# A change to a kernel

A Trainium2 kernel in raw Bass. Each change is traced through the code before it is run; then its result is given, and at the end why.

## The inputs

From the reference program:

~~~python
kernel_name = 'mk_conv_seq_d2_conv_nchw512_r2_78c13a'
~~~

The reference program's inputs, by name, type and shape:

~~~text
x: float32 [2, 256, 32, 32]
L0_conv_bn1_g: float32 [256]
L0_conv_bn1_b: float32 [256]
L0_conv_bn2_g: float32 [256]
L0_conv_bn2_b: float32 [256]
L0_conv_qw: float32 [8, 32, 32]
L0_conv_kw: float32 [8, 32, 32]
L0_conv_vw: float32 [8, 32, 32]
L0_conv_out_w: float32 [256, 256]
L0_conv_out_b: float32 [256]
L0_conv_off_dw_w: float32 [32, 1, 6, 6]
L0_conv_off_dw_b: float32 [32]
L0_conv_off_pw_w: float32 [2, 32]
L0_conv_cpb_w1: float32 [2, 64]
L0_conv_cpb_b1: float32 [64]
L0_conv_cpb_w2: float32 [64, 64]
L0_conv_cpb_b2: float32 [64]
L0_conv_cpb_w3: float32 [64, 1]
L0_conv_cpb_b3: float32 [1]
L0_conv_mlp_w1: float32 [1024, 256]
L0_conv_mlp_b1: float32 [1024]
L0_conv_mlp_w2: float32 [256, 1024]
L0_conv_mlp_b2: float32 [256]
L1_conv_W_qkv: float32 [256, 768]
L1_conv_b_qkv: float32 [768]
L1_conv_W_out: float32 [256, 256]
L1_conv_b_out: float32 [256]
~~~

## The kernel

This version passes the check below. Parts that the changes do not touch are left out, as marked.

~~~python
import concourse.bass as bass
from concourse import mybir
from contextlib import ExitStack
import numpy as np
P = 128
B, C, H, W = 2, 256, 32, 32
N = H * W
CT = C // P
T = B * CT
NH, D = 8, 32
G = B * NH
HP = P // D
KD = 8
J = KD * KD
FT = 4 * C // P
TAPS, STRIDE = 6, 4
PADW, PADR = W + 2, 36
CH = 64
HALF = N // 2
NK = N // P
BN_INV = 1.0 / float(np.sqrt(np.float32(1.0 + 1e-5)))
SCALE = D ** -0.5
CHUNKS, STEPS = 8, 64
PARTS_S = [0, 0, 1, 1, 0, 2]
PARTS_W = [0, 1, 0, 1, 2, 0]
NR = len(PARTS_S)
ROWS = 4 * NR + 3
RING = 4
AHEAD2 = 3
AHEAD1 = AHEAD2 + RING
LOG_MAX = 1.5
Q_STACK, K_STACK = [0, 0, 1, 1], [0, 1, 0, 1]
PSCALE = 2.0 ** 12
UNITS = 2 * NK
VEC = {}
# ... lines 36 to 41 left out
NVEC = _at
def build(nc, d, out):
    fp32, bf16, fp16, fp32r = mybir.dt.float32, mybir.dt.bfloat16, mybir.dt.float16, mybir.dt.float32r
    i32 = mybir.dt.int32
    ALU, ACT, AX = mybir.AluOpType, mybir.ActivationFunctionType, mybir.AxisListType
    ctx = ExitStack()
    with ctx:
        def sb(name, shape, dt=fp32):
            return ctx.enter_context(nc.sbuf_tensor(name, shape, dt))
        def sem(name):
            return ctx.enter_context(nc.semaphore(name))
        def dram(name, shape, dt):
            return nc.dram_tensor(name, shape, dt, kind="Internal").ap()
        grid_d = dram("grid_d", [2 * G, J], fp32)
        s_d = dram("s_d", [3, 2, G, J * W], bf16)
# ... lines 57 to 60 left out
        ident = sb("ident", [P, P])
        gridj = sb("gridj", [2 * G, J])
        gridq = sb("gridq", [2 * G, W])
        X = sb("X", [P, T, N])
        XN = sb("XN", [P, T, N])
        qpad = sb("qpad", [P, T * PADR + 4, PADW])
        qw = sb("qw", [P, CT, P])
# ... lines 68 to 71 left out
        m2 = sb("m2", [P, FT, C])
# ... lines 73 to 88 left out
        w2bd = sb("w2bd", [P, P])
        w2T = sb("w2T", [P, P])
        w2h, w2l = sb("w2h", [P, P], fp32r), sb("w2l", [P, P], fp32r)
        w3s = sb("w3s", [P, 2 * P], bf16)
        cs = sb("cs", [P, 12])
        sx = sb("sx", [P, G + 1, CHUNKS, W], bf16)
        sy = sb("sy", [P, G + 1, CHUNKS, W], bf16)
        BT = sb("BT", [P, G, HALF])
# ... lines 97 to 101 left out
        gb = m1[:, :, :]
# ... lines 103 to 107 left out
        smax, ssum, srec = ([sb(f"{n}{i}", [P, NK]) for i in range(2)] for n in ("smax", "ssum", "srec"))
        pos = BT[0:2 * G, 0:4, :].rearrange("p a b -> p (a b)")
        pp = BT[0:2 * G, 4:8, :].rearrange("p a b -> p (a b)")
        pn = BT[0:2 * G, 8:12, :].rearrange("p a b -> p (a b)")
        s3 = BT[0:2 * G, 12:16, :].rearrange("p a b -> p (a b)")
        xnT = big[:, 0:4, :]
        wsm = big[:, 4:12, :]
        att = [big[:, r:r + 2, :].rearrange("p h (c q) -> p h c q", c=2) for r in (0, 6)]
        prob = [big[:, 10 + i // 2, HALF * (i % 2):HALF * (i % 2 + 1)] for i in range(4)]
        ao = big[:, 2:6, :]
        hm = big[:, 6:10, :].rearrange("p a b -> p (a b)").rearrange("p (f n) -> p f n", f=FT)
        spt = [gb[0:2 * G, 0, :].bitcast(bf16), gb[0:2 * G, 1, :].bitcast(bf16), m2[0:2 * G, 0:4, :].rearrange("p a b -> p (a b)").bitcast(bf16)]
        ps = ctx.enter_context(nc.psum_tensor("ps", [P, 8 * 512], fp32))
        def bank(i, n=1):
            return ps[:, 512 * i:512 * (i + n)]
        z1 = [bank(i) for i in (0, 1, 5, 6)]
        z2 = [bank(i) for i in (2, 3)]
        def v(name, i=0, n=1):
            a = VEC[name][0] + i
            return vec[:, a:a + n]
        ld_vec, ld_bd, ld_w1, ld_late = (sem(x) for x in ("ld_vec", "ld_bd", "ld_w1", "ld_late"))
        ld_x = [sem(f"ld_x{b}") for b in range(B)]
        cleared = sem("cleared")
        dve_chain = sem("dve_chain")
        scales_ready, xn_ready, q_ready, q_saved = (sem(x) for x in ("scales_ready", "xn_ready", "q_ready", "q_saved"))
        xT_ready, xT_saved, conv_ready, gelu_ready = (sem(x) for x in ("xT_ready", "xT_saved", "conv_ready", "gelu_ready"))
        pwl_ready, pw_ready, off_ready, gxy_ready = (sem(x) for x in ("pwl_ready", "pw_ready", "off_ready", "gxy_ready"))
        grid_out, grid_in, w1p_ready, w1_out, w1_in = (sem(x) for x in ("grid_out", "grid_in", "w1p_ready", "w1_out", "w1_in"))
        pn_ready, ln_ready, sparts_ready, s_out, s_in = (sem(x) for x in ("pn_ready", "ln_ready", "sparts_ready", "s_out", "s_in"))
        ws_ready, kv_ready, kv_saved, k_ready, v_ready, k_saved, v_saved = (
            sem(x) for x in ("ws_ready", "kv_ready", "kv_saved", "k_ready", "v_ready", "k_saved", "v_saved"))
        abs_ready, hat_ready = sem("abs_ready"), sem("hat_ready")
        q_copied, qk_ready = sem("q_copied"), sem("qk_ready")
        mv_ready, z1_ready, h1h_ready, h1l_ready, z2_ready, h2_ready, h2h_ready = (
            sem(x) for x in ("mv_ready", "z1_ready", "h1h_ready", "h1l_ready", "z2_ready", "h2_ready", "h2h_ready"))
        h2l_pool, h2l_dve, bias_ready, bias_saved = (sem(x) for x in ("h2l_pool", "h2l_dve", "bias_ready", "bias_saved"))
        bound_in, bound_ready, w2s_ready, w2sT_ready, w2_ready = (
            sem(x) for x in ("bound_in", "bound_ready", "w2s_ready", "w2sT_ready", "w2_ready"))
        max_found, max_moved, sum_found, sum_inverted = (sem(x) for x in ("max_found", "max_moved", "sum_found", "sum_inverted"))
        shifted, exped, normed, aT_ready, aT_saved, o_ready, o_saved = (
            sem(x) for x in ("shifted", "exped", "normed", "aT_ready", "aT_saved", "o_ready", "o_saved"))
# ... lines 149 to 160 left out
        V = big[:, 0:4, :].rearrange("p a b -> p (a b)").rearrange("p (j n d) -> p j n d", j=NK, n=G)
        V3 = BT[:, 0:12, :].rearrange("p a b -> p (a b)").bitcast(bf16).rearrange("p (j n a d) -> p j n a d", j=NK, n=G, a=3)
        VR = big[:, 4:8, :].rearrange("p a b -> p (a b)").rearrange("p (j n d) -> p j n d", j=NK, n=G)
        RES = big[:, 4:8, :].rearrange("p a b -> p (a b)").rearrange("p (i n d) -> p i n d", i=NK, n=G)
        rT = XN
        PR = [big[:, 8, :], big[:, 9, :]]
        PTH = [big[:, 10, HALF * i:HALF * (i + 1)].bitcast(fp16) for i in range(2)]
        PTL = [big[:, 11, HALF * i:HALF * (i + 1)].bitcast(fp16) for i in range(2)]
        part = [[BT[:, 4 * i + 2 * a:4 * i + 2 * a + 2, :].rearrange("p a b -> p (a b)").bitcast(fp32r) for a in range(2)]
                for i in range(2)]
        QS = [h1h[:, 2 * i:2 * i + 2, :].rearrange("p a b -> p (a b)") for i in range(2)]
        KS = [h1l[:, 2 * i:2 * i + 2, :].rearrange("p a b -> p (a b)") for i in range(2)]
        O3 = [BT[:, 12, 96 * i:96 * (i + 1)] for i in range(2)]
        OS = [BT[:, 13, 32 * i:32 * (i + 1)] for i in range(2)]
# ... lines 175 to 181 left out
        def _(sp):
            sp.dma_start(vec[:, :], d["vecs"]).then_inc(ld_vec, 16)
            for b in range(B):
                sp.dma_start(X[:, CT * b:CT * (b + 1), :], x_v[:, b]).then_inc(ld_x[b], 16)
            sp.dma_start(ident[:, :], d["ident"]).then_inc(ld_vec, 16)
            sp.dma_start(gridj[:, :], d["gridj"]).then_inc(ld_vec, 16)
            sp.dma_start(gridq[:, :], d["gridq"]).then_inc(ld_vec, 16)
            sp.wait_ge(cleared, 6)
            for w, src in ((qw, "qwT"), (kw, "kwT"), (vw, "vwT")):
                for h in range(HP):
                    sp.dma_start(w[D * h:D * (h + 1), :, D * h:D * (h + 1)],
                                 d[src].rearrange("(t h) c o -> h c t o", h=HP)[h]).then_inc(ld_bd, 16)
            for h in range(2):
                sp.dma_start(w2bd[CH * h:CH * (h + 1), CH * h:CH * (h + 1)], d["cw2"]).then_inc(ld_bd, 16)
                sp.dma_start(w2T[CH * h:CH * (h + 1), CH * h:CH * (h + 1)], d["cw2T"]).then_inc(ld_bd, 16)
            sp.wait_ge(w1p_ready, 1)
            sp.dma_start(w1_d, w1p[:, :, :]).then_inc(w1_out, 16)
            sp.wait_ge(w1_out, 16)
            for jh in range(2):
                for c in range(2):
                    for r in range(NR):
                        row = 2 * NR * jh + NR * c + r
                        sp.dma_start(wl1[row:row + 97:32, CH * jh:CH * (jh + 1)],
                                     w1_d[c, PARTS_W[r]:PARTS_W[r] + 1, :].to_broadcast((4, CH))).then_inc(w1_in, 16)
                for a in range(3):
                    sp.dma_start(wl1[4 * NR + a:4 * NR + a + 97:32, CH * jh:CH * (jh + 1)],
                                 w1_d[2, a:a + 1, :].to_broadcast((4, CH))).then_inc(w1_in, 16)
            sp.wait_ge(gxy_ready, 1)
            sp.dma_start(grid_d, gxy[:, :]).then_inc(grid_out, 16)
            sp.wait_ge(sparts_ready, 3)
            for a in range(3):
                sp.dma_start(s_d[a].rearrange("c g n -> (c g) n"), spt[a]).then_inc(s_out, 16)
            sp.wait_ge(s_out, 48)
            sp.wait_ge(cleared, 9 + G + 1)
            sv = s_d.rearrange("a c g (h q n) -> a c h q g n", h=2, q=4)
            for jh in range(2):
                for c in range(2):
                    for r in range(NR):
                        row = 2 * NR * jh + NR * c + r
                        dst = (sx, sy)[c]
                        sp.dma_start(dst[row:row + 97:32, 0:G, :, :].rearrange("p g a b -> p g (a b)"),
                                     sv[PARTS_S[r], c, jh]).then_inc(s_in, 16)
            sp.wait_ge(grid_out, 16)
            sp.dma_start(gb[:, :, :].rearrange("p a b -> p (a b)"),
                         grid_d.rearrange("a b -> (a b)").partition_broadcast(P)).then_inc(grid_in, 16)
            sp.wait_ge(ws_ready, NK)
            sp.wait_ge(q_copied, T)
            for dst, src, n in ((outw, "out_wT", CT), (m1, "m1T", CT), (m2, "m2T", FT), (wqkv, "wqkv", CT), (wout, "wout", CT)):
                sp.dma_start(dst[:, :, :], d[src].rearrange("(t p) n -> p t n", p=P)).then_inc(ld_late, 16)
            sp.dma_start(bv[:, :, :], d["bv"].partition_broadcast(P)).then_inc(ld_late, 16)
            for n in range(2 * T):
                which, t = n // T, n % T
                dst = (q_d, k_d)[which]
                for a, ready in enumerate((f_hi, f_lo)):
                    sp.wait_ge(ready, n + 1)
                    sp.dma_start(dst[a, P * t:P * (t + 1), :], part[n % 2][a].bitcast(fp32)).then_inc(parts_out[n % 2], 16)
            def load_head(i, n):
                for r in range(HP):
                    sp.dma_start(QS[i][D * r:D * (r + 1), :].bitcast(fp32), q_d[Q_STACK[r], bass.ds(n * D, D), :]).then_inc(st_in[i], 16)
                    sp.dma_start(KS[i][D * r:D * (r + 1), :].bitcast(fp32), k_d[K_STACK[r], bass.ds(n * D, D), :]).then_inc(st_in[i], 16)
# ... lines 242 to 259 left out
        def _(pool):
            for m in (qw[:, :, :], kw[:, :, :], vw[:, :, :], w2T[:, :], w2bd[:, :], wl1[:, :],
                      qpad[:, :, :], pwl[:, :, :, :], sy[:, :, :, :]):
                pool.memset(m, 0.0).then_inc(cleared, 1)
            for m in (ks[:, :, :, :], vs[:, :, :, :]):
                pool.memset(m, 0.0).then_inc(kv_cleared, 1)
            pool.wait_ge(ld_vec, 64)
            for g in range(G + 1):
                pool.tensor_copy(sx[:, g, :, :], v("one_rows").unsqueeze(2).to_broadcast((P, CHUNKS, W))).then_inc(cleared, 1)
            def spread(i, g, jj):
                shape = (P, H, W)
                pool.tensor_tensor(mv[i][:, :].rearrange("p (a b) -> p a b", a=H),
                                   sx[:, g, jj, :].unsqueeze(1).to_broadcast(shape),
                                   sy[:, g, jj, :].unsqueeze(2).to_broadcast(shape), ALU.add).then_inc(mv_ready, 1)
            pool.wait_ge(q_saved, 2 * T)
            pool.wait_ge(xT_ready, 2 * T)
            for t in range(T):
                row = PADR * t + 1
                pool.tensor_copy(XN[:, t, :].rearrange("p (a b) -> p a b", b=W), qpad[:, row:row + H, 1:1 + W]).then_inc(q_copied, 1)
            pool.wait_ge(s_in, 16 * 4 * NR)
            def low2(m):
                if m % RING != RING - 1:
                    pool.tensor_tensor(h2l[m % RING], h2[m % RING], h2h[m % RING], ALU.subtract).then_inc(h2l_pool, 1)
            spread(0, 0, 0)
            spread(1, 0, 1)
            for m in range(AHEAD2):
                pool.wait_ge(h2h_ready, m + 1)
                low2(m)
            with pool.Fori(0, G) as g:
                for m in range(AHEAD2, STEPS + AHEAD2):
                    if m % RING != RING - 1:
                        pool.wait_ge(h2h_ready, STEPS * g + m + 1)
                        low2(m)
                    if m % 8 == 6:
                        c = m // 8 + 2
                        pool.wait_ge(z1_ready, STEPS * g + 8 * (c - 1))
                        spread(c % 2, g + c // CHUNKS, c % CHUNKS)
            for u in range(G):
                pr = prob[u % 4].rearrange("p (i j) -> p i j", j=J)
                pool.wait_ge(sum_inverted, u + 1)
                pool.tensor_tensor(pr, pr, srec[u % 2][:, :].unsqueeze(2).to_broadcast((P, NK, J)), ALU.mult).then_inc(normed, 1)
            pool.wait_ge(ld_late, 16 * 6)
            pool.tensor_scalar(wqkv[:, :, 0:C], wqkv[:, :, 0:C], SCALE, None, ALU.mult).then_inc(qw_scaled, 1)
            pool.tensor_scalar(v("bq", 0, CT), v("bq", 0, CT), SCALE, None, ALU.mult).then_inc(qw_scaled, 1)
            pool.wait_ge(v_split, 1)
            pool.sem_inc(o_done, 2)
            with pool.Fori(0, G // 2) as k:
                for i in range(UNITS):
                    pool.wait_ge(oo_saved, UNITS * k + i + 3)
                    pool.tensor_tensor(OS[i % 2], O3[i % 2][:, 0:D], O3[i % 2][:, D:2 * D], ALU.add).then_inc(o_sum, 1)
                    pool.wait_ge(o_sum, UNITS * k + i + 1)
                    pool.tensor_tensor(RES[:, i % NK, 2 * k + i // NK, :], OS[i % 2], O3[i % 2][:, 2 * D:3 * D], ALU.add).then_inc(o_done, 1)
        @block.scalar
        def _(act):
# ... lines 314 to 325 left out
            act.activation(off[:, :], ps[0:2 * G, 0:J], ACT.Tanh).then_inc(off_ready, 1)
            act.wait_ge(pn_ready, 1)
            act.activation(pp, pp, ACT.Ln, bias=1.0).then_inc(ln_ready, 1)
            act.wait_ge(pn_ready, 2)
            act.activation(pn, pn, ACT.Ln, bias=1.0).then_inc(ln_ready, 1)
            act.wait_ge(grid_in, 16)
            for i in range(NK + 1):
                dst, src, pixel = (hx[:, :], gb[:, 0, :], v("px")) if i == 0 else (wsm[:, i - 1, :], gb[:, 1, :], v("py", i - 1))
                act.activation(dst, src, ACT.Abs, scale=-1.0, bias=pixel).then_inc(abs_ready, 1)
                act.wait_ge(abs_ready, i + 1)
                act.activation(dst, dst, ACT.Relu, scale=-1.0, bias=1.0).then_inc(hat_ready, 1)
            act.wait_ge(kv_ready, 1)
            act.activation(kvs[:, :, :], bank(1)[:, 0:T * J].rearrange("p (t j) -> p t j", t=T), ACT.Identity).then_inc(kv_saved, 1)
# ... lines 339 to 348 left out
            def high1(m):
                act.activation(h1h[:, m % RING, :], z1[m % RING], ACT.Relu).then_inc(h1h_ready, 1)
            def relu2(m):
                act.activation(h2[m % RING], z2[m % 2], ACT.Relu, bias=cs[:, 9:10]).then_inc(h2_ready, 1)
            for m in range(RING):
                act.wait_ge(z1_ready, m + 1)
                high1(m)
            act.wait_ge(w2_ready, 1)
            for m in range(AHEAD2):
                act.wait_ge(z2_ready, m + 1)
# ... lines 359 to 403 left out
            def exps(u):
                act.activation(PR[u % 2], bank(2 * (u % 2), 2), ACT.Exp, bias=aneg[u % 2][:, :],
                               accum_out=asum[u % 4][:, :]).then_inc(pr_ready, 1)
            def highT(u, hf):
                act.activation(PTH[u % 2][:, HALF * hf:HALF * (hf + 1)], bank(4 + hf), ACT.Copy, scale=PSCALE).then_inc(pTh_ready, 1)
# ... lines 409 to 431 left out
        def _(dve):
            chain = [0]
            def link(ins):
                chain[0] += 1
                ins.then_inc(dve_chain, 1)
                dve.wait_ge(dve_chain, chain[0])
            dve.wait_ge(ld_vec, 64)
            dve.tensor_scalar(sc[:, 0:CT], v("bn1_g", 0, CT), BN_INV, None, ALU.mult).then_inc(scales_ready, 1)
            dve.tensor_scalar(sc[:, CT:2 * CT], v("bn2_g", 0, CT), BN_INV, None, ALU.mult)
            dve.wait_ge(ld_w1, 16)
            link(dve.tensor_copy(w1p[:, 0, :], w1s[:, :]))
            link(dve.tensor_tensor(w1r[:, :], w1s[:, :], w1p[:, 0, :], ALU.subtract))
            link(dve.tensor_copy(w1p[:, 1, :], w1r[:, :]))
            dve.tensor_tensor(w1p[:, 2, :], w1r[:, :], w1p[:, 1, :], ALU.subtract).then_inc(w1p_ready, 1)
            dve.wait_ge(ld_bd, 16 * (3 * HP + 4))
            link(dve.tensor_scalar(w2h[:, :], w2bd[:, :], -1.0, None, ALU.mult))
            link(dve.tensor_tensor(w2l[:, :], w2bd[:, :], w2h[:, :].bitcast(fp32), ALU.max))
            link(dve.tensor_scalar(cs[:, 0:2], v("cw1T", 0, 2), -1.0, None, ALU.mult))
            link(dve.tensor_tensor(cs[:, 0:2], cs[:, 0:2], v("cw1T", 0, 2), ALU.max))
            link(dve.tensor_tensor(cs[:, 2:3], cs[:, 0:1], cs[:, 1:2], ALU.add))
            link(dve.tensor_scalar(cs[:, 3:4], v("cb1"), -1.0, None, ALU.mult))
            link(dve.tensor_tensor(cs[:, 3:4], cs[:, 3:4], v("cb1"), ALU.max))
            link(dve.scalar_tensor_tensor(cs[:, 4:5], cs[:, 2:3], LOG_MAX, cs[:, 3:4], ALU.mult, ALU.add))
            dve.sem_inc(bound_in, 1)
            link(dve.tensor_scalar(cs[:, 5:6], v("cb2"), -1.0, None, ALU.mult))
            link(dve.tensor_tensor(cs[:, 5:6], cs[:, 5:6], v("cb2"), ALU.max))
            link(dve.tensor_scalar(cs[:, 6:7], v("cw3"), -1.0, None, ALU.mult))
            link(dve.tensor_tensor(cs[:, 6:7], cs[:, 6:7], v("cw3"), ALU.max))
            dve.wait_ge(bound_ready, 1)
            link(dve.tensor_tensor(cs[:, 7:8], bank(0)[:, 0:1], cs[:, 5:6], ALU.add))
            link(dve.tensor_tensor(cs[:, 7:8], cs[:, 7:8], cs[:, 6:7], ALU.mult))
            link(dve.tensor_scalar(cs[:, 7:8], cs[:, 7:8], 2.0 ** -40, None, ALU.max))
            link(dve.tensor_scalar(cs[:, 7:8].bitcast(i32), cs[:, 7:8].bitcast(i32), 0x7F800000, None, ALU.bitwise_and))
            link(dve.reciprocal(cs[:, 8:9], cs[:, 7:8]))
            link(dve.scalar_tensor_tensor(cs[:, 8:9], cs[:, 8:9], 2.0 ** 14, cs[:, 6:7], ALU.mult, ALU.mult))
            link(dve.tensor_tensor(cs[:, 9:10], v("cb2"), cs[:, 8:9], ALU.mult))
            link(dve.tensor_scalar(w2T[:, :], w2T[:, :], cs[:, 8:9], None, ALU.mult))
            dve.sem_inc(w2s_ready, 1)
            dve.wait_ge(cleared, 5)
            link(dve.memset(w3s[:, :], 0.0))
            link(dve.tensor_scalar(cs[:, 10:11], v("cw3"), 0.0, None, ALU.is_gt))
            link(dve.tensor_scalar(cs[:, 11:12], v("cw3"), 0.0, None, ALU.is_lt))
            link(dve.tensor_tensor(cs[:, 10:11], cs[:, 10:11], cs[:, 11:12], ALU.subtract))
            for h in range(2):
                a, b = CH * h, CH * (h + 1)
                link(dve.scalar_tensor_tensor(w3s[a:b, P - 1 + 32 * h:P + 32 * h], cs[a:b, 7:8], 2.0 ** -14, cs[a:b, 10:11], ALU.mult, ALU.mult))
            dve.wait_ge(w2sT_ready, 1)
            link(dve.tensor_copy(w2h[:, :], bank(0)[:, 0:P]))
            dve.tensor_tensor(w2l[:, :], bank(0)[:, 0:P], w2h[:, :].bitcast(fp32), ALU.subtract).then_inc(w2_ready, 1)
            dve.wait_ge(cleared, 8)
            for h in range(HP):
                for t in range(T):
                    last = dve.tensor_copy(pwl[D * h:D * (h + 1), t, :, HP * t + h], vec[D * h:D * (h + 1), VEC["pw"][0]:VEC["pw"][0] + 2])
            last.then_inc(pwl_ready, 1)
            for r in range(2 * T):
                t, hf = r // 2, r % 2
                dve.wait_ge(q_ready, r + 1)
                row = PADR * t + 1 + (H // 2) * hf
                dve.tensor_copy(qpad[:, row:row + H // 2, 1:1 + W], bank(r).rearrange("p (a b) -> p a b", b=W)).then_inc(q_saved, 1)
            dve.wait_ge(q_saved, 2 * T)
            for tap in range(TAPS * TAPS):
# ... lines 493 to 499 left out
            dve.wait_ge(off_ready, 1)
            link(dve.scalar_tensor_tensor(vpos[:, :], off[:, :], 4.0, gridj[:, :], ALU.mult, ALU.add))
            link(dve.tensor_scalar(npos[:, :], vpos[:, :], 2.0 / (KD - 1), -1.0, ALU.mult, ALU.add))
            link(dve.tensor_scalar(gxy[:, :], npos[:, :], 1.0, W / 2.0, ALU.add, ALU.mult))
            link(dve.tensor_scalar(gxy[:, :], gxy[:, :], -0.5, None, ALU.add))
            dve.sem_inc(gxy_ready, 1)
            shape = (2 * G, J, W)
            r3 = "p (j q) -> p j q"
            link(dve.tensor_tensor(pos.rearrange(r3, j=J), gridq[:, :].unsqueeze(1).to_broadcast(shape),
                                   npos[:, :].unsqueeze(2).to_broadcast(shape), ALU.subtract))
            dve.tensor_scalar(pp, pos, 0.0, None, ALU.max).then_inc(pn_ready, 1)
            dve.tensor_scalar(pn, pos, -1.0, 0.0, ALU.mult, ALU.max).then_inc(pn_ready, 1)
            dve.wait_ge(ln_ready, 2)
            link(dve.tensor_tensor(s3, pp, pn, ALU.subtract))
            link(dve.tensor_copy(spt[0], s3))
            link(dve.tensor_tensor(pos, s3, spt[0], ALU.subtract))
            link(dve.tensor_copy(spt[1], pos))
            dve.tensor_tensor(spt[2], pos, spt[1], ALU.subtract).then_inc(sparts_ready, 3)
            dve.wait_ge(hat_ready, 1)
            for k in range(NK):
                dve.wait_ge(hat_ready, k + 2)
                dve.tensor_tensor(wsm[:, k, :], wsm[:, k, :], hx[:, :], ALU.mult).then_inc(ws_ready, 1)
            def low1(m):
                dve.scalar_tensor_tensor(h1l[:, m % RING, :], z1[m % RING], 0.0, h1h[:, m % RING, :].bitcast(fp32),
                                         ALU.max, ALU.subtract).then_inc(h1l_ready, 1)
            def high2(m):
                dve.tensor_copy(h2h[m % RING], h2[m % RING]).then_inc(h2h_ready, 1)
            dve.wait_ge(s_out, 48)
            dve.sem_inc(bias_saved, 1)
            for m in range(RING):
                dve.wait_ge(h1h_ready, m + 1)
                low1(m)
            for m in range(AHEAD2):
                dve.wait_ge(h2_ready, m + 1)
                high2(m)
                dve.wait_ge(h1h_ready, m + RING + 1)
                low1(m + RING)
            with dve.Fori(0, G) as g:
                for m in range(AHEAD2, STEPS + AHEAD2):
# ... lines 539 to 542 left out
                    if m % RING == RING - 1:
                        dve.wait_ge(h2h_ready, STEPS * g + m + 1)
                        dve.tensor_tensor(h2l[m % RING], h2[m % RING], h2h[m % RING], ALU.subtract).then_inc(h2l_dve, 1)
                dve.wait_ge(bias_ready, g + 1)
                dve.tensor_copy(BT[:, g, :], bank(4)).then_inc(bias_saved, 1)
            dve.wait_ge(bias_saved, G + 1)
            shape = (P, NK, J)
            for u in range(G + 1):
                if u < G:
                    sim = bank(u % 2).rearrange("p (i j) -> p i j", j=J)
                    dve.wait_ge(qk_ready, u + 1)
                    dve.tensor_reduce(smax[u % 2][:, :], sim, AX.X, ALU.max).then_inc(max_found, 1)
                if u >= 1:
                    pr = prob[(u - 1) % 4].rearrange("p (i j) -> p i j", j=J)
                    dve.wait_ge(exped, u)
                    dve.tensor_reduce(ssum[(u - 1) % 2][:, :], pr, AX.X, ALU.add).then_inc(sum_found, 1)
                if u < G:
                    dve.wait_ge(max_found, u + 1)
                    dve.tensor_scalar(smax[u % 2][:, :], smax[u % 2][:, :], v("cb3"), None, ALU.add).then_inc(max_moved, 1)
                if u >= 1:
                    dve.wait_ge(sum_found, u)
                    if u >= 3:
                        dve.wait_ge(normed, u - 2)
                    dve.reciprocal(srec[(u - 1) % 2][:, :], ssum[(u - 1) % 2][:, :]).then_inc(sum_inverted, 1)
                if u < G:
                    if u >= 4:
                        dve.wait_ge(aT_ready, u - 3)
                    dve.wait_ge(max_moved, u + 1)
                    dve.scalar_tensor_tensor(prob[u % 4].rearrange("p (i j) -> p i j", j=J), sim, v("cb3"),
                                             smax[u % 2][:, :].unsqueeze(2).to_broadcast(shape), ALU.add, ALU.subtract).then_inc(shifted, 1)
            for n in range(T):
                b, hf = n // 2, n % 2
                for ct in range(CT):
                    r = CT * n + ct
                    xs = X[:, CT * b + ct, HALF * hf:HALF * (hf + 1)]
                    dve.wait_ge(y_ready, r + 1)
                    dve.scalar_tensor_tensor(xs, bank(r % 4), v("out_b", ct), xs, ALU.add, ALU.add).then_inc(x1_ready, 1)
            for n in range(T):
                b, hf = n // 2, n % 2
                for ct in range(CT):
# ... lines 583 to 585 left out
                    dve.wait_ge(xn2_ready, r + 1)
                    dve.scalar_tensor_tensor(xs, bank(4 + r % 4), v("mlp_b2", ct), xs, ALU.add, ALU.add).then_inc(x2_ready, 1)
            for n in range(2 * NK):
                b, jt = n // NK, n % NK
                dve.wait_ge(vv_ready, n + 1)
                dve.tensor_tensor(V[:, jt, NH * b:NH * (b + 1), :], bank(4 + n % 4)[:, 0:C].rearrange("p (n d) -> p n d", d=D),
                                  bv[:, :, :], ALU.add).then_inc(vv_saved, 1)
            dve.wait_ge(qw_scaled, 2)
            for n in range(2 * T):
# ... lines 595 to 597 left out
                dve.scalar_tensor_tensor(part[i][1], bank(2 * i, 2), v(("bq", "bk")[which], t % CT), part[i][0].bitcast(fp32),
                                         ALU.add, ALU.subtract).then_inc(f_lo, 1)
            for i in range(2):
                dve.wait_ge(parts_out[i], 32 * T)
# ... lines 602 to 608 left out
            def maxes(u):
                dve.tensor_reduce(aneg[u % 2][:, :], bank(2 * (u % 2), 2), AX.X, ALU.max, negate=True).then_inc(mx_ready, 1)
            def lowT(u, hf):
                half = slice(HALF * hf, HALF * (hf + 1))
                dve.scalar_tensor_tensor(PTL[u % 2][:, half], bank(4 + hf), PSCALE, PTH[u % 2][:, half],
                                         ALU.mult, ALU.subtract).then_inc(pTl_ready, 1)
            for u in range(3):
                dve.wait_ge(sc_ready, u + 1)
# ... lines 617 to 622 left out
            with dve.Fori(0, G // 2) as k:
                for i in range(UNITS):
# ... lines 625 to 627 left out
                    dve.wait_ge(oo_saved, UNITS * k + i + 1)
                    dve.reciprocal(arec[i % 2][:, :], asum[i % 4][:, :]).then_inc(rec_done, 1)
                    for hf in range(2):
                        dve.wait_ge(pTh_ready, 2 * (UNITS * k + i + 1) + hf + 1)
                        lowT(i + 1, hf)
            for n in range(2 * T):
                b, ct, hf = n // 4, n // 2 % 2, n % 2
                xs = X[:, CT * b + ct, HALF * hf:HALF * (hf + 1)]
                dve.wait_ge(fin_ready, n + 1)
                dve.scalar_tensor_tensor(xs, bank(4 + n % 4), v("b_out", ct), xs, ALU.add, ALU.add).then_inc(fin_saved, 1)
        @block.tensor
        def _(pe):
            pe.wait_ge(bound_in, 1)
            pe.matmul(bank(0)[:, 0:1], w2l[:, :].bitcast(fp32), cs[:, 4:5], start=True, stop=True).then_inc(bound_ready, 1)
            pe.wait_ge(w2s_ready, 1)
            pe.wait_ge(ld_vec, 64)
            pe.transpose(bank(0)[:, 0:P], w2T[:, :], ident[:, :]).then_inc(w2sT_ready, 1)
            pe.wait_ge(w2_ready, 1)
            for t in range(T):
                pe.wait_ge(xn_ready, t + 1)
                for hf in range(2):
                    pe.matmul(bank(2 * t + hf), qw[:, t % CT, :], XN[:, t, HALF * hf:HALF * (hf + 1)],
                              start=True, stop=True).then_inc(q_ready, 1)
            pe.wait_ge(ld_vec, 64)
            for r in range(2 * T):
                pe.wait_ge(q_saved, r + 1)
                for i in range(4):
                    k = 4 * (r % 2) + i
                    last = pe.transpose(bank(r)[:, P * i:P * (i + 1)], XN[:, r // 2, P * k:P * (k + 1)], ident[:, :])
                last.then_inc(xT_ready, 1)
            pe.wait_ge(gelu_ready, 1)
            pe.wait_ge(pwl_ready, 1)
            pe.wait_ge(xT_saved, 2 * T)
            for t in range(T):
                last = pe.matmul(ps[0:2 * G, 0:J], pwl[:, t, :, :].rearrange("p c g -> p (c g)"), gel[:, 9 * t:9 * t + KD, :],
                                 start=(t == 0), stop=(t == T - 1))
            last.then_inc(pw_ready, 1)
            for k in range(NK):
                pe.wait_ge(ws_ready, k + 1)
                for t in range(T):
                    for h in range(HP):
                        g = HP * t + h
                        last = pe.matmul(ps[D * h:D * (h + 1), 512 + J * t:512 + J * (t + 1)],
                                         xnT[:, t, P * k + D * h:P * k + D * (h + 1)], wsm[:, k, J * g:J * (g + 1)],
                                         start=(k == 0 and t == 0), stop=(k == NK - 1), skip_group_check=True)
            last.then_inc(kv_ready, 1)
            pe.wait_ge(kv_saved, 1)
            for t in range(T):
                last = pe.matmul(bank(2)[:, J * t:J * (t + 1)], kw[:, t % CT, :], kvs[:, t, :], start=True, stop=True)
            last.then_inc(k_ready, 1)
            for t in range(T):
# ... lines 679 to 682 left out
            def layer1(m, g):
                c, q, hf = m // 8, m % 8 // 2, m % 2
                if m % 8 == 0:
                    pe.wait_ge(mv_ready, CHUNKS * g + c + 1)
                pe.matmul(z1[m % RING], wl1[32 * q:32 * q + ROWS, :], mv[c % 2][32 * q:32 * q + ROWS, HALF * hf:HALF * (hf + 1)],
                          start=True, stop=True).then_inc(z1_ready, 1)
            def layer2(m, g):
                pe.wait_ge(h1l_ready, STEPS * g + m + 1)
                pe.matmul(z2[m % 2], w2h[:, :], h1h[:, m % RING, :], start=True, stop=False)
                pe.matmul(z2[m % 2], w2h[:, :], h1l[:, m % RING, :], start=False, stop=False)
                pe.matmul(z2[m % 2], w2l[:, :], h1h[:, m % RING, :], start=False, stop=True).then_inc(z2_ready, 1)
            def layer3(m, g):
                c, q, hf = m // 8, m % 8 // 2, m % 2
                if m % RING == RING - 1:
                    pe.wait_ge(h2l_dve, STEPS // RING * g + (m + 1) // RING)
                else:
                    pe.wait_ge(h2l_pool, (STEPS - STEPS // RING) * g + m + 1 - (m + 1) // RING)
                a = P - 1 - (J * hf + 8 * q + c)
                pe.matmul(bank(4), w3s[:, a:a + P], h2h[m % RING], start=(m == 0), stop=False)
                return pe.matmul(bank(4), w3s[:, a:a + P], h2l[m % RING], start=False, stop=(m == STEPS - 1))
            pe.wait_ge(w1_in, 16 * (4 * NR + 6))
            pe.wait_ge(v_ready, 1)
            for m in range(RING):
                layer1(m, 0)
            for m in range(AHEAD2):
                if m >= 2:
                    pe.wait_ge(h2_ready, m - 1)
                layer2(m, 0)
                layer1(m + RING, 0)
            with pe.Fori(0, G) as g:
                for i in range(STEPS):
# ... lines 714 to 720 left out
            def sims(u):
                t, i = u // 4, u % 4
                if u >= 2:
                    pe.wait_ge(shifted, u - 1)
                sim = bank(u % 2).rearrange("p (f h j) -> p f h j", f=2, h=HP)
                for h in range(HP):
                    pe.matmul(sim[:, :, h, :], BT[:, HP * t + h, P * i:P * (i + 1)], ident[:, :],
                              start=(h == 0), stop=False, skip_group_check=True)
                for hf in range(2):
                    last = pe.matmul(bank(u % 2)[:, 256 * hf:256 * (hf + 1)], XN[:, t, P * (4 * hf + i):P * (4 * hf + i + 1)],
                                     ks[:, t, :, :].rearrange("p h j -> p (h j)"), start=False, stop=True, skip_group_check=True)
                last.then_inc(qk_ready, 1)
            def values(t):
                pe.wait_ge(aT_saved, 4 * (t + 1))
                if t >= 2:
                    pe.wait_ge(o_saved, t - 1)
                for hf in range(2):
                    for c in range(2):
                        a = 512 * (4 + 2 * (t % 2) + hf)
                        last = pe.matmul(ps[2 * D * c:2 * D * (c + 1), a:a + HALF], vs[:, t, c, :], att[t % 2][:, hf, c, :],
                                         start=True, stop=True)
                last.then_inc(o_ready, 1)
# ... lines 743 to 745 left out
            pe.wait_ge(bias_saved, G + 1)
            pe.wait_ge(q_copied, T)
            pe.wait_ge(k_saved, HP)
            pe.wait_ge(v_saved, 2)
            sims(0)
# ... lines 751 to 817 left out
            def scores(u):
                i, it = u // NK % 2, u % NK
                for jh in range(2):
                    last = pe.matmul(bank(2 * (u % 2) + jh), QS[i][:, P * it:P * (it + 1)], KS[i][:, HALF * jh:HALF * (jh + 1)],
                                     start=True, stop=True)
                last.then_inc(sc_ready, 1)
            def turn(u, hf):
                for i in range(4):
                    jt = 4 * hf + i
                    last = pe.transpose(bank(4 + hf)[:, P * i:P * (i + 1)], PR[u % 2][:, P * jt:P * (jt + 1)], ident[:, :])
                last.then_inc(pT_ready, 1)
            def weigh(u, k):
                for jt in range(NK):
                    for pT in (PTH, PTL):
                        last = pe.matmul(bank(6 + u % 2)[:, 0:3 * D], pT[u % 2][:, P * jt:P * (jt + 1)],
                                         V3[:, jt, 2 * k + u // NK, :, :].rearrange("p a d -> p (a d)"),
                                         start=(jt == 0 and pT is PTH), stop=(jt == NK - 1 and pT is PTL))
                last.then_inc(oo_ready, 1)
            pe.wait_ge(v_split, 1)
            pe.wait_ge(f_lo, 2 * T)
            pe.wait_ge(st_in[0], 16 * 2 * HP)
            scores(0)
            scores(1)
# ... lines 841 to 844 left out
            with pe.Fori(0, G // 2) as k:
                for i in range(UNITS):
                    if i + 3 == NK:
                        pe.wait_ge(st_in[1], 16 * 2 * HP * (k + 1))
                    if i + 3 == UNITS:
                        pe.wait_ge(st_in[0], 16 * 2 * HP * (k + 2))
                    pe.wait_ge(pr_ready, UNITS * k + i + 2)
                    scores(i + 3)
# ... lines 853 to 879 left out
def kernel(**inputs):
# ... lines 881 to 886 left out
    def col(x):
        return x.reshape(-1, P).T
    def rep(x, n):
        return _np.tile(x, (n, 1))
# ... lines 891 to 904 left out
    arrays = {
        "x": a["x"].reshape(B, C, N), "vecs": vecs, "ident": _np.eye(P, dtype=_np.float32),
        "gridj": _np.concatenate([_np.tile(j % KD, (G, 1)), _np.tile(j // KD, (G, 1))]).astype(_np.float32),
        "gridq": _np.tile(gq, (2 * G, 1)),
# ... lines 909 to 915 left out
    d = {k: nc.dram_tensor("in_" + k, v.shape, _mybir.dt.from_np(v.dtype), kind="ExternalInput").ap() for k, v in arrays.items()}
    out = nc.dram_tensor("out", (B, C, N), _mybir.dt.float32, kind="ExternalOutput").ap()
# ... lines 918 to 921 left out
~~~

## The check

Each version is built for the chip and then run in the instruction-level simulator with its race detector on. The run must end, and the outputs must be finite and agree with the reference within bounds. A version can fail by a data race, a semaphore race, a deadlock, NaN or inf, wrong values, a read of memory that it has not written, or a refusal by the build. The simulator fills memory that was never written with NaN and refuses most reads of bytes that still belong to an earlier tile.

## Change 1, to the kernel above

~~~diff
--- before.py
+++ after.py
@@ -116,7 +116,7 @@
         prob = [big[:, 10 + i // 2, HALF * (i % 2):HALF * (i % 2 + 1)] for i in range(4)]
         ao = big[:, 2:6, :]
         hm = big[:, 6:10, :].rearrange("p a b -> p (a b)").rearrange("p (f n) -> p f n", f=FT)
-        spt = [gb[0:2 * G, 0, :].bitcast(bf16), gb[0:2 * G, 1, :].bitcast(bf16), m2[0:2 * G, 0:4, :].rearrange("p a b -> p (a b)").bitcast(bf16)]
+        spt = [qpad[:, :, :].rearrange("p a b -> p (a b)")[0:2 * G, N * a:N * (a + 1)].bitcast(bf16) for a in range(3)]
         ps = ctx.enter_context(nc.psum_tensor("ps", [P, 8 * 512], fp32))
         def bank(i, n=1):
             return ps[:, 512 * i:512 * (i + n)]
@@ -133,7 +133,8 @@
         xT_ready, xT_saved, conv_ready, gelu_ready = (sem(x) for x in ("xT_ready", "xT_saved", "conv_ready", "gelu_ready"))
         pwl_ready, pw_ready, off_ready, gxy_ready = (sem(x) for x in ("pwl_ready", "pw_ready", "off_ready", "gxy_ready"))
         grid_out, grid_in, w1p_ready, w1_out, w1_in = (sem(x) for x in ("grid_out", "grid_in", "w1p_ready", "w1_out", "w1_in"))
-        pn_ready, ln_ready, sparts_ready, s_out, s_in = (sem(x) for x in ("pn_ready", "ln_ready", "sparts_ready", "s_out", "s_in"))
+        pn_ready, ln_ready, sparts_ready, s_in = (sem(x) for x in ("pn_ready", "ln_ready", "sparts_ready", "s_in"))
+        s_out = [sem(f"s_out{a}") for a in range(3)]
         ws_ready, kv_ready, kv_saved, k_ready, v_ready, k_saved, v_saved = (
             sem(x) for x in ("ws_ready", "kv_ready", "kv_saved", "k_ready", "v_ready", "k_saved", "v_saved"))
         abs_ready, hat_ready = sem("abs_ready"), sem("hat_ready")
@@ -208,22 +209,35 @@
                                  w1_d[2, a:a + 1, :].to_broadcast((4, CH))).then_inc(w1_in, 16)
             sp.wait_ge(gxy_ready, 1)
             sp.dma_start(grid_d, gxy[:, :]).then_inc(grid_out, 16)
-            sp.wait_ge(sparts_ready, 3)
-            for a in range(3):
-                sp.dma_start(s_d[a].rearrange("c g n -> (c g) n"), spt[a]).then_inc(s_out, 16)
-            sp.wait_ge(s_out, 48)
-            sp.wait_ge(cleared, 9 + G + 1)
-            sv = s_d.rearrange("a c g (h q n) -> a c h q g n", h=2, q=4)
-            for jh in range(2):
-                for c in range(2):
-                    for r in range(NR):
-                        row = 2 * NR * jh + NR * c + r
-                        dst = (sx, sy)[c]
-                        sp.dma_start(dst[row:row + 97:32, 0:G, :, :].rearrange("p g a b -> p g (a b)"),
-                                     sv[PARTS_S[r], c, jh]).then_inc(s_in, 16)
             sp.wait_ge(grid_out, 16)
             sp.dma_start(gb[:, :, :].rearrange("p a b -> p (a b)"),
                          grid_d.rearrange("a b -> (a b)").partition_broadcast(P)).then_inc(grid_in, 16)
+            sv = s_d.rearrange("a c g (h q n) -> a c h q g n", h=2, q=4)
+            def send(a):
+                sp.wait_ge(sparts_ready, a + 1)
+                sp.dma_start(s_d[a].rearrange("c g n -> (c g) n"), spt[a]).then_inc(s_out[a], 16)
+            def place(c, r):
+                for jh in range(2):
+                    row = 2 * NR * jh + NR * c + r
+                    dst = (sx, sy)[c]
+                    sp.dma_start(dst[row:row + 97:32, 0:G, :, :].rearrange("p g a b -> p g (a b)"),
+                                 sv[PARTS_S[r], c, jh]).then_inc(s_in, 16)
+            send(0)
+            sp.wait_ge(s_out[0], 16)
+            sp.wait_ge(cleared, 9 + G + 1)
+            rows = [[(c, r) for r in range(NR) if PARTS_S[r] == a for c in range(2)] for a in range(3)]
+            for c, r in rows[0][:3]:
+                place(c, r)
+            send(1)
+            for c, r in rows[0][3:]:
+                place(c, r)
+            sp.wait_ge(s_out[1], 16)
+            send(2)
+            for c, r in rows[1]:
+                place(c, r)
+            sp.wait_ge(s_out[2], 16)
+            for c, r in rows[2]:
+                place(c, r)
             sp.wait_ge(ws_ready, NK)
             sp.wait_ge(q_copied, T)
             for dst, src, n in ((outw, "out_wT", CT), (m1, "m1T", CT), (m2, "m2T", FT), (wqkv, "wqkv", CT), (wout, "wout", CT)):
@@ -443,41 +457,6 @@
             link(dve.tensor_tensor(w1r[:, :], w1s[:, :], w1p[:, 0, :], ALU.subtract))
             link(dve.tensor_copy(w1p[:, 1, :], w1r[:, :]))
             dve.tensor_tensor(w1p[:, 2, :], w1r[:, :], w1p[:, 1, :], ALU.subtract).then_inc(w1p_ready, 1)
-            dve.wait_ge(ld_bd, 16 * (3 * HP + 4))
-            link(dve.tensor_scalar(w2h[:, :], w2bd[:, :], -1.0, None, ALU.mult))
-            link(dve.tensor_tensor(w2l[:, :], w2bd[:, :], w2h[:, :].bitcast(fp32), ALU.max))
-            link(dve.tensor_scalar(cs[:, 0:2], v("cw1T", 0, 2), -1.0, None, ALU.mult))
-            link(dve.tensor_tensor(cs[:, 0:2], cs[:, 0:2], v("cw1T", 0, 2), ALU.max))
-            link(dve.tensor_tensor(cs[:, 2:3], cs[:, 0:1], cs[:, 1:2], ALU.add))
-            link(dve.tensor_scalar(cs[:, 3:4], v("cb1"), -1.0, None, ALU.mult))
-            link(dve.tensor_tensor(cs[:, 3:4], cs[:, 3:4], v("cb1"), ALU.max))
-            link(dve.scalar_tensor_tensor(cs[:, 4:5], cs[:, 2:3], LOG_MAX, cs[:, 3:4], ALU.mult, ALU.add))
-            dve.sem_inc(bound_in, 1)
-            link(dve.tensor_scalar(cs[:, 5:6], v("cb2"), -1.0, None, ALU.mult))
-            link(dve.tensor_tensor(cs[:, 5:6], cs[:, 5:6], v("cb2"), ALU.max))
-            link(dve.tensor_scalar(cs[:, 6:7], v("cw3"), -1.0, None, ALU.mult))
-            link(dve.tensor_tensor(cs[:, 6:7], cs[:, 6:7], v("cw3"), ALU.max))
-            dve.wait_ge(bound_ready, 1)
-            link(dve.tensor_tensor(cs[:, 7:8], bank(0)[:, 0:1], cs[:, 5:6], ALU.add))
-            link(dve.tensor_tensor(cs[:, 7:8], cs[:, 7:8], cs[:, 6:7], ALU.mult))
-            link(dve.tensor_scalar(cs[:, 7:8], cs[:, 7:8], 2.0 ** -40, None, ALU.max))
-            link(dve.tensor_scalar(cs[:, 7:8].bitcast(i32), cs[:, 7:8].bitcast(i32), 0x7F800000, None, ALU.bitwise_and))
-            link(dve.reciprocal(cs[:, 8:9], cs[:, 7:8]))
-            link(dve.scalar_tensor_tensor(cs[:, 8:9], cs[:, 8:9], 2.0 ** 14, cs[:, 6:7], ALU.mult, ALU.mult))
-            link(dve.tensor_tensor(cs[:, 9:10], v("cb2"), cs[:, 8:9], ALU.mult))
-            link(dve.tensor_scalar(w2T[:, :], w2T[:, :], cs[:, 8:9], None, ALU.mult))
-            dve.sem_inc(w2s_ready, 1)
-            dve.wait_ge(cleared, 5)
-            link(dve.memset(w3s[:, :], 0.0))
-            link(dve.tensor_scalar(cs[:, 10:11], v("cw3"), 0.0, None, ALU.is_gt))
-            link(dve.tensor_scalar(cs[:, 11:12], v("cw3"), 0.0, None, ALU.is_lt))
-            link(dve.tensor_tensor(cs[:, 10:11], cs[:, 10:11], cs[:, 11:12], ALU.subtract))
-            for h in range(2):
-                a, b = CH * h, CH * (h + 1)
-                link(dve.scalar_tensor_tensor(w3s[a:b, P - 1 + 32 * h:P + 32 * h], cs[a:b, 7:8], 2.0 ** -14, cs[a:b, 10:11], ALU.mult, ALU.mult))
-            dve.wait_ge(w2sT_ready, 1)
-            link(dve.tensor_copy(w2h[:, :], bank(0)[:, 0:P]))
-            dve.tensor_tensor(w2l[:, :], bank(0)[:, 0:P], w2h[:, :].bitcast(fp32), ALU.subtract).then_inc(w2_ready, 1)
             dve.wait_ge(cleared, 8)
             for h in range(HP):
                 for t in range(T):
@@ -509,12 +488,50 @@
                                    npos[:, :].unsqueeze(2).to_broadcast(shape), ALU.subtract))
             dve.tensor_scalar(pp, pos, 0.0, None, ALU.max).then_inc(pn_ready, 1)
             dve.tensor_scalar(pn, pos, -1.0, 0.0, ALU.mult, ALU.max).then_inc(pn_ready, 1)
+            dve.wait_ge(ld_bd, 16 * (3 * HP + 4))
+            link(dve.tensor_scalar(w2h[:, :], w2bd[:, :], -1.0, None, ALU.mult))
+            link(dve.tensor_tensor(w2l[:, :], w2bd[:, :], w2h[:, :].bitcast(fp32), ALU.max))
+            link(dve.tensor_scalar(cs[:, 0:2], v("cw1T", 0, 2), -1.0, None, ALU.mult))
+            link(dve.tensor_tensor(cs[:, 0:2], cs[:, 0:2], v("cw1T", 0, 2), ALU.max))
+            link(dve.tensor_tensor(cs[:, 2:3], cs[:, 0:1], cs[:, 1:2], ALU.add))
+            link(dve.tensor_scalar(cs[:, 3:4], v("cb1"), -1.0, None, ALU.mult))
+            link(dve.tensor_tensor(cs[:, 3:4], cs[:, 3:4], v("cb1"), ALU.max))
+            link(dve.scalar_tensor_tensor(cs[:, 4:5], cs[:, 2:3], LOG_MAX, cs[:, 3:4], ALU.mult, ALU.add))
+            dve.sem_inc(bound_in, 1)
             dve.wait_ge(ln_ready, 2)
             link(dve.tensor_tensor(s3, pp, pn, ALU.subtract))
-            link(dve.tensor_copy(spt[0], s3))
+            dve.wait_ge(q_copied, T)
+            dve.tensor_copy(spt[0], s3).then_inc(sparts_ready, 1)
+            dve.wait_ge(sparts_ready, 1)
             link(dve.tensor_tensor(pos, s3, spt[0], ALU.subtract))
-            link(dve.tensor_copy(spt[1], pos))
-            dve.tensor_tensor(spt[2], pos, spt[1], ALU.subtract).then_inc(sparts_ready, 3)
+            dve.tensor_copy(spt[1], pos).then_inc(sparts_ready, 1)
+            dve.wait_ge(sparts_ready, 2)
+            dve.tensor_tensor(spt[2], pos, spt[1], ALU.subtract).then_inc(sparts_ready, 1)
+            link(dve.tensor_scalar(cs[:, 5:6], v("cb2"), -1.0, None, ALU.mult))
+            link(dve.tensor_tensor(cs[:, 5:6], cs[:, 5:6], v("cb2"), ALU.max))
+            link(dve.tensor_scalar(cs[:, 6:7], v("cw3"), -1.0, None, ALU.mult))
+            link(dve.tensor_tensor(cs[:, 6:7], cs[:, 6:7], v("cw3"), ALU.max))
+            dve.wait_ge(bound_ready, 1)
+            link(dve.tensor_tensor(cs[:, 7:8], bank(0)[:, 0:1], cs[:, 5:6], ALU.add))
+            link(dve.tensor_tensor(cs[:, 7:8], cs[:, 7:8], cs[:, 6:7], ALU.mult))
+            link(dve.tensor_scalar(cs[:, 7:8], cs[:, 7:8], 2.0 ** -40, None, ALU.max))
+            link(dve.tensor_scalar(cs[:, 7:8].bitcast(i32), cs[:, 7:8].bitcast(i32), 0x7F800000, None, ALU.bitwise_and))
+            link(dve.reciprocal(cs[:, 8:9], cs[:, 7:8]))
+            link(dve.scalar_tensor_tensor(cs[:, 8:9], cs[:, 8:9], 2.0 ** 14, cs[:, 6:7], ALU.mult, ALU.mult))
+            link(dve.tensor_tensor(cs[:, 9:10], v("cb2"), cs[:, 8:9], ALU.mult))
+            link(dve.tensor_scalar(w2T[:, :], w2T[:, :], cs[:, 8:9], None, ALU.mult))
+            dve.sem_inc(w2s_ready, 1)
+            dve.wait_ge(cleared, 5)
+            link(dve.memset(w3s[:, :], 0.0))
+            link(dve.tensor_scalar(cs[:, 10:11], v("cw3"), 0.0, None, ALU.is_gt))
+            link(dve.tensor_scalar(cs[:, 11:12], v("cw3"), 0.0, None, ALU.is_lt))
+            link(dve.tensor_tensor(cs[:, 10:11], cs[:, 10:11], cs[:, 11:12], ALU.subtract))
+            for h in range(2):
+                a, b = CH * h, CH * (h + 1)
+                link(dve.scalar_tensor_tensor(w3s[a:b, P - 1 + 32 * h:P + 32 * h], cs[a:b, 7:8], 2.0 ** -14, cs[a:b, 10:11], ALU.mult, ALU.mult))
+            dve.wait_ge(w2sT_ready, 1)
+            link(dve.tensor_copy(w2h[:, :], bank(0)[:, 0:P]))
+            dve.tensor_tensor(w2l[:, :], bank(0)[:, 0:P], w2h[:, :].bitcast(fp32), ALU.subtract).then_inc(w2_ready, 1)
             dve.wait_ge(hat_ready, 1)
             for k in range(NK):
                 dve.wait_ge(hat_ready, k + 2)
@@ -524,7 +541,6 @@
                                          ALU.max, ALU.subtract).then_inc(h1l_ready, 1)
             def high2(m):
                 dve.tensor_copy(h2h[m % RING], h2[m % RING]).then_inc(h2h_ready, 1)
-            dve.wait_ge(s_out, 48)
             dve.sem_inc(bias_saved, 1)
             for m in range(RING):
                 dve.wait_ge(h1h_ready, m + 1)
@@ -637,12 +653,6 @@
                 dve.scalar_tensor_tensor(xs, bank(4 + n % 4), v("b_out", ct), xs, ALU.add, ALU.add).then_inc(fin_saved, 1)
         @block.tensor
         def _(pe):
-            pe.wait_ge(bound_in, 1)
-            pe.matmul(bank(0)[:, 0:1], w2l[:, :].bitcast(fp32), cs[:, 4:5], start=True, stop=True).then_inc(bound_ready, 1)
-            pe.wait_ge(w2s_ready, 1)
-            pe.wait_ge(ld_vec, 64)
-            pe.transpose(bank(0)[:, 0:P], w2T[:, :], ident[:, :]).then_inc(w2sT_ready, 1)
-            pe.wait_ge(w2_ready, 1)
             for t in range(T):
                 pe.wait_ge(xn_ready, t + 1)
                 for hf in range(2):
@@ -662,6 +672,11 @@
                 last = pe.matmul(ps[0:2 * G, 0:J], pwl[:, t, :, :].rearrange("p c g -> p (c g)"), gel[:, 9 * t:9 * t + KD, :],
                                  start=(t == 0), stop=(t == T - 1))
             last.then_inc(pw_ready, 1)
+            pe.wait_ge(bound_in, 1)
+            pe.matmul(bank(0)[:, 0:1], w2l[:, :].bitcast(fp32), cs[:, 4:5], start=True, stop=True).then_inc(bound_ready, 1)
+            pe.wait_ge(w2s_ready, 1)
+            pe.wait_ge(ld_vec, 64)
+            pe.transpose(bank(0)[:, 0:P], w2T[:, :], ident[:, :]).then_inc(w2sT_ready, 1)
             for k in range(NK):
                 pe.wait_ge(ws_ready, k + 1)
                 for t in range(T):
@@ -701,6 +716,7 @@
                 pe.matmul(bank(4), w3s[:, a:a + P], h2h[m % RING], start=(m == 0), stop=False)
                 return pe.matmul(bank(4), w3s[:, a:a + P], h2l[m % RING], start=False, stop=(m == STEPS - 1))
             pe.wait_ge(w1_in, 16 * (4 * NR + 6))
+            pe.wait_ge(w2_ready, 1)
             pe.wait_ge(v_ready, 1)
             for m in range(RING):
                 layer1(m, 0)
~~~

### Trace

1. Hunks in order.
- `spt`: three views in `qpad`, partitions 0:32, instead of `gb`/`m2`.
- Semaphores: one `s_out` becomes `s_out[0..2]`.
- SP: the `gb` broadcast moves ahead of the split; `send(a)` and `place(c, r)` interleave, with `sparts_ready` waited at 1, 2, 3.
- DVE: the w2/cs block (with its `ld_bd`, `bound_ready`, `cleared, 5`, `w2sT_ready` waits) moves from before the `pwl` fill to after the `pn` writes, and is partly split around the `spt` work; a wait on `q_copied` is added.
- DVE: `dve.wait_ge(s_out, 48)` removed.
- PE: the bound matmul and w2T transpose (bank 0) move from the head of the stream to after the `pw` matmuls; `w2_ready` moves to before layer 1.

2. Sizes of the new `spt`. T=4, so `qpad` has (4*36+4)*34 = 5032 fp32 per partition. Views cover 0:1024, 1024:2048, 2048:3072. Each bitcasts to 2048 bf16, and J*W = 64*32 = 2048, matching `s3` (4*512) and `s_d[a]`. In bounds, rows 0:32 = 2*G.

3. Who still reads `qpad` when `spt[0]` is written? Pool reads it in the copies to `XN`, each incrementing `q_copied`; DVE has `dve.wait_ge(q_copied, T)` just ahead. The tap loop is on DVE itself, with its body left out; it precedes `conv_ready`, hence `off_ready`, which DVE has already waited for. Closed for the printed readers. Aliases of `qpad` in the left-out lines cannot be judged.

4. The bf16 chain. `tensor_copy(spt[0], s3)` increments `sparts_ready` to 1, DVE waits for 1, then reads `spt[0]`. `pos` is linked, `spt[1]` brings 2, waited, and `spt[2]` brings 3. SP waits at 1, 2, 3 before each store. Every read-after-write has its wait.

5. Do the placements count right? PARTS_S = [0,0,1,1,0,2]: part 0 has r=0,1,4, giving 6 pairs; part 1 has 4; part 2 has 2. That is 12 pairs times two `jh` = 24 DMAs, so 384 = 16*4*NR, which Pool awaits. Part 0 rows follow `s_out[0]`, part 1 rows `s_out[1]`, part 2 rows `s_out[2]`. Each `s_out` has a single 16 increment, so no mix of DMAs can meet a wait. `cleared` at 9+16+1 = 26 equals 9 memsets plus 17 copies.

6. The removed `s_out` wait on DVE. Low1 waits on `h1h_ready`, which follows `z1_ready`, `mv_ready`, Pool's wait on 384 of `s_in`, and so SP's waits on all three `s_out`. The order survives transitively. The `sem_inc(bias_saved, 1)` may come earlier, but the first layer 3 still depends on that chain.

7. Can the new waits form a cycle? DVE waits for `q_copied`; Pool needs `q_saved` 8 and `xT_ready` 8, both from work before. ACT needs `pn_ready`, which DVE gives before its `ln_ready` wait. PE reaches `bound_in` after `pw_ready`; DVE gives `bound_in` after `off_ready`, before waiting on `bound_ready`. PE then needs `w2s_ready`, given after `bound_ready`; DVE then needs `w2sT_ready`, which PE gives without waiting for `w2_ready`. SP's `grid_out` needs only `gxy_ready`. No cycle.

8. Bank 0 in the new place. ACT reads `ps[0:32, 0:64]` for Tanh and increments `off_ready`. DVE waits for that before `bound_in`, and PE waits for `bound_in` before writing `bank(0)[:, 0:1]`. The transpose waits `w2s_ready`, after DVE's linked read. The next PE matmuls use bank 1; layer 1's return to bank 0 waits `w2_ready`. Ordered.

9. Now the waits that left with the PE head block. Previously the first PE instruction was preceded by `pe.wait_ge(bound_in, 1)`, and DVE gave `bound_in` only after `dve.wait_ge(ld_bd, 16 * (3 * HP + 4))`, 256. So PE was ordered after every `ld_bd` DMA. Those DMAs include `sp.dma_start(w[D * h:D * (h + 1), :, D * h:D * (h + 1)], ...)` for `qw`. Now PE opens with `pe.wait_ge(xn_ready, t + 1)` and then `pe.matmul(bank(2 * t + hf), qw[:, t % CT, :], XN[...])`. Does anything else put `qw` first?

10. Candidates. PE has no wait on `ld_bd` or `cleared` in its printed lines up to here. `xn_ready` comes from ACT, in left-out lines 314 to 325. DVE's contribution there is `scales_ready`, given after `ld_vec` only. The X loads are earlier DMAs on SP, and `qw` loads are issued later, behind `sp.wait_ge(cleared, 6)`. The Trainium skill's DMA page says completion is not FIFO per issuing engine, and that the order to rely on is the completion semaphore; in any case `qw` is issued after X, so X landing says nothing of `qw`. DVE's `q_saved` and later waits come after these matmuls.

11. First trip, t=0: X batch 0 lands, ACT normalises, `xn_ready` = 1, PE loads `qw[:, 0, :]`. Meanwhile Pool's memset of `qw` and the four `qw` DMAs have no edge to PE. `kw`, `vw` and `w2T` are used after `bound_in`, so they keep their order; only `qw` lost it. The only possible closure is an ACT wait on `ld_bd` in the left-out lines. ACT's normalisation has no use for the block-diagonal weights, so none is needed there by its own work, but those lines are not printed.

12. The other moved block on DVE: `pwl` uses `cleared` 8, `qpad` cleared is the seventh memset, both covered by `dve.wait_ge(cleared, 8)`. The earlier `gb` broadcast writes `m1`, no longer shared with `spt`; ACT reads after `grid_in`. The late `m1T` load waits `ws_ready` 8, after the hats. Fine on the printed lines.

13. Weighing: splitting, counts and bank 0 hold. The one open fault is that the first q matmuls read `qw` with no order against the DMAs that fill it and the memset before, since the route through `bound_in` moved below them. The forecast is a data race on `qw`, subject to the unprinted ACT waits; wrong values would only be its consequence.

Verdict before the run: it fails with a data race (chance of passing: 20 in 100).

### Result

The version failed with a data race.

~~~text
RaceCondition: Single-core race (core 0)
READ(qw) without proper synchronization with prior op WRITE(qw) which is Pool instruction #5, but this READ is only synchronized with Pool instructions through #4.
Prior Instruction I-282 :  PL Memset out=[dt.float32@qw_set:[[256, 128], [1, 256]]] mode=Const constant=0  update:S[cleared]++1
Current Instruction I-3178 :  PE Matmult wait:S[xn_ready]>=1 out=[dt.float32@ps_set:[[4096, 128], [1, 512]]] in=[dt.float32@XN_set:[[4096, 128], [1, 512]], dt.float32@qw_set:[[256, 128], [1, 128]]] start_tensor_calc=True stop_tensor_calc=True tile_size=(128, 128) tile_position=(0, 0)  update:S[q_ready]++1
~~~

## Trying a fix

Steps 9 to 11 found this fault. The message's READ(qw) is the first q matmul, holding `xn_ready` 1; its WRITE(qw) is Pool's memset I-282, Pool instruction #5, while PE knows Pool only through #4. PE must again wait for `ld_bd` at 256, which orders both the memset and the loads.

~~~diff
--- before.py
+++ after.py
@@ -654,4 +654,5 @@
         @block.tensor
         def _(pe):
+            pe.wait_ge(ld_bd, 16 * (3 * HP + 4))
             for t in range(T):
                 pe.wait_ge(xn_ready, t + 1)
~~~

The 16 block-diagonal DMAs bring `ld_bd` to exactly 256, and SP issues them after `cleared` 6, so the new wait orders PE after the `qw` memset and loads. None of them needs PE, so no cycle arises. The `bound_in` block stays where the change put it. The remaining risk is a second race on a buffer that left-out lines place over `qpad`, or one that the earlier `gb` broadcast exposes. A pass is more likely than not. Chance of passing: 80 in 100.

The patched version passed the check.

The run confirms that the wait at `ld_bd` 256 orders the `qw` memset and loads before the first q matmul; the patched version was not run on a chip. It cures the fault. The count also covers the `kw`, `vw`, `w2bd` and `w2T` loads, so PE's overlap with those is given up, as it was in the kernel. The split of `s_out` and the moved `gb` broadcast were run only together with the rest.

## Why change 1 failed

The deciding rule is from the Trainium skill's architecture and DMA pages: engines synchronise only through semaphores, and data has landed only at the full completion increment. Before the change the head block of PE protected these reads, because DVE gave `bound_in` after its own wait on `ld_bd`. A chip could therefore multiply by zeros, old bytes or half-loaded weights; not run.

The trace in hindsight. The forecast was right. Steps 9 to 11 decided it, and they hold. Step 12 calls the `pwl` fill a moved block, but the diff leaves it in place and moves the w2/cs block from in front of it; the verdict does not rest on that.

Step 10 rested on left-out ACT lines; the result settles that they order neither the `qw` memset nor the DMAs issued behind it before the `qw` read. Steps 3 and 12 also leaned partly on unprinted lines. The patched version keeps the relocated `spt`, the split `s_out` and the bank 0 order, so the check raised nothing against steps 2 to 8.

To carry over. When a block with semaphore waits is moved later on an engine, list every buffer that instructions now running ahead of it read or write, and find for each a remaining order, direct or through another engine's waits, after the earlier accesses that conflict with it, such as its memset and its DMA. Here `qw` was ordered only through waits placed for other PE instructions.
